# A change to a kernel

A Trainium2 kernel in raw Bass. Each change is traced through the code before it is run; then its result is given, and at the end why.

## The inputs

From the reference program:

~~~python
kernel_name = 'mk_seq_preln_d1_jaxref_r8_92be91'
_drawn_inputs = setup_inputs
def setup_inputs(seed: int=0):
    np.random.seed(seed)
    _w = jnp.asarray
    def _L0_attn_setup():
        import jax, jax.numpy as jnp
        import numpy as np
        B, L, D = (2, 256, 256)
        H, HK = (32, 8)
        HD = D // H
        W = 128
        key = jax.random.key(seed)
        ks = jax.random.split(key, 5)
        s = 1.0 / np.sqrt(D).astype(np.float32)
        return {'x': jax.random.normal(ks[0], (B, L, D), jnp.float32), 'wq': jax.random.normal(ks[1], (D, D), jnp.float32) * s, 'wk': jax.random.normal(ks[2], (D, HK * HD), jnp.float32) * s, 'wv': jax.random.normal(ks[3], (D, HK * HD), jnp.float32) * s, 'wo': jax.random.normal(ks[4], (D, D), jnp.float32) * s}
    _L0_attn_in = _L0_attn_setup()
    def _L0_ffn_setup():
        import jax, jax.numpy as jnp
        import numpy as np
        E, TOPK, H, I, NSH = (8, 2, 256, 640, 2)
        B, S = (2, 128)
        key = jax.random.key(seed)
        ks = jax.random.split(key, 8)
        sc = 0.02
        return {'x': jax.random.normal(ks[0], (B, S, H), dtype=jnp.float32), 'w_router': jax.random.normal(ks[1], (E, H), dtype=jnp.float32), 'wg': jax.random.normal(ks[2], (E, I, H), dtype=jnp.float32) * sc, 'wu': jax.random.normal(ks[3], (E, I, H), dtype=jnp.float32) * sc, 'wd': jax.random.normal(ks[4], (E, H, I), dtype=jnp.float32) * sc, 'sg': jax.random.normal(ks[5], (NSH, I, H), dtype=jnp.float32) * sc, 'su': jax.random.normal(ks[6], (NSH, I, H), dtype=jnp.float32) * sc, 'sd': jax.random.normal(ks[7], (NSH, H, I), dtype=jnp.float32) * sc}
    _L0_ffn_in = _L0_ffn_setup()
    _d = {'L0_attn_x': _L0_attn_in['x'], 'L0_attn_wq': _L0_attn_in['wq'], 'L0_attn_wk': _L0_attn_in['wk'], 'L0_attn_wv': _L0_attn_in['wv'], 'L0_attn_wo': _L0_attn_in['wo'], 'L0_ffn_w_router': _L0_ffn_in['w_router'], 'L0_ffn_wg': _L0_ffn_in['wg'], 'L0_ffn_wu': _L0_ffn_in['wu'], 'L0_ffn_wd': _L0_ffn_in['wd'], 'L0_ffn_sg': _L0_ffn_in['sg'], 'L0_ffn_su': _L0_ffn_in['su'], 'L0_ffn_sd': _L0_ffn_in['sd']}
    _x0 = _d['L0_attn_x']
    _d['L0_attn_x'] = jax.random.normal(jax.random.fold_in(jax.random.key(seed), 1), (2, 1024, 256), dtype=_x0.dtype)
    del _x0
    return _d
def setup_inputs(seed=0):
    import zlib
    import numpy as np
    out = dict(_drawn_inputs(seed))
    spreads = {}
    factors = {'L0_ffn_w_router': 3.41, 'L0_ffn_wg': 2.991, 'L0_ffn_wu': 2.963, 'L0_ffn_wd': 2.961}
    for name, (base, spread) in spreads.items():
        noise = np.random.default_rng([zlib.crc32(name.encode()), seed]).standard_normal(out[name].shape)
        drawn = base * np.exp(spread * noise) if base else spread * noise
        out[name] = jnp.asarray(drawn.astype(out[name].dtype))
    for name, factor in factors.items():
        out[name] = (out[name] * factor).astype(out[name].dtype)
    return out
~~~

## The kernel

This version passes the check below. Parts that the changes do not touch are left out, as marked.

~~~python
from contextlib import ExitStack
import numpy as np
import concourse.bass as bass
from concourse import mybir
P = 128
B, L, D = 2, 1024, 256
T = B * L
NT = T // P
H, KV, HD = 32, 8, 8
REP = H // KV
BAND = 128
E, TOPK, I, NSH = 8, 2, 640, 2
KD = D // P
KI = I // P
NC = 4
CT = T // NC
TPC = CT // P
NG = B * KV
EPS = 1e-5
MASKED = -10000000000.0
LEAST = -88.7
SCALE = 1.0 / float(np.sqrt(np.float32(HD)))
BOUNDED = 40.0
ROUNDING = 1.02
# ... lines 25 to 34 stand in the diff
assert KI * D == BW
WSLOTS = 4
PRODUCTS = ((0, 0), (0, 1), (1, 0))
UP_PRODUCTS = ((0, 0), (1, 0), (0, 1))
ALU = mybir.AluOpType
ACT = mybir.ActivationFunctionType
# ... lines 41 to 47 left out
QC, KT = L // 512, L // P
FIRST = 1
QP, QW = L // (2 * P), 2 * P
RING = 12
BUFS = 3
LAG = 3
def slot_of(e):
    return (e + 2) % WSLOTS
def tiles_of(a):
    masked = [2 * a, 2 * a - 1 if a else 2, 2 * a + 1]
    return masked + [kt for kt in range(KT) if kt not in masked]
UNIT = [(a, kt) for a in range(QP) for kt in tiles_of(a)]
UNITS = len(UNIT)
def source_of(a):
    return a * KT
def below_of(a):
    return a * KT + 1
def own_of(a):
    return a * KT + 2
# ... lines 67 to 92 left out
    order, at = [], [[] for _ in range(UNITS)]
# ... lines 94 to 104 left out
        at[j].sort(key=lambda v: (-v[0], order.index(v[1])))
    return {k: i for i, k in enumerate(order)}, at
VALUE_NO, VALUES_AT = value_order()
# ... lines 108 to 119 left out
def build(nc, x, wq, wk, wv, wo, wr, wexp, wsh, out):
    q_scr = nc.dram_tensor("q_scr", [PARTS, NG, HD, REP * L], BF16).ap()
    k_scr = nc.dram_tensor("k_scr", [PARTS, NG * HD, L], BF16).ap()
    shift_scr = nc.dram_tensor("shift_scr", [NG, SHIFT_ROWS, REP * KT, P], BF16).ap()
# ... lines 124 to 127 left out
    with ctx:
        def sb(name, shape, dt=F32):
            return ctx.enter_context(nc.sbuf_tensor(name, shape, dt))[tuple(slice(None) for _ in shape)]
        def sem(name):
            return ctx.enter_context(nc.semaphore(name))
        xres = sb("xres", [P, NT, D])
        ident = sb("ident", [P, P])
        stats = sb("stats", [P, TPC, 6])
        meanvar = sb("meanvar", [P, TPC, 2])
        rstd = sb("rstd", [P, TPC])
# ... lines 138 to 165 left out
        before = sb("before", [P, P], BF16)
# ... lines 167 to 186 left out
        def carve(n):
            a = arena[:, top[0]:top[0] + n]
            top[0] += n
            assert top[0] <= ARENA, top[0]
            return a
# ... lines 192 to 194 left out
        xn1 = carve(2 * TPC * D).rearrange("p (s t d) -> p s t d", s=2, d=D)
# ... lines 196 to 200 left out
        gkst = carve(L // 2).bitcast(BF16)
        top[0] = WSLOT
        xnc = carve(TPC * D).rearrange("p (t d) -> p t d", d=D)
# ... lines 204 to 206 left out
        assert top[0] <= ring_end
# ... lines 208 to 210 left out
        pos_hot = [xres[:, TPC:3 * TPC, :].rearrange("p t d -> p (t d)").rearrange("p (t q) -> p t q", t=NT),
# ... lines 212 to 217 left out
        wk_sb = carve(KD * KV * HD).rearrange("p (k n) -> p k n", k=KD)
        wv_sb = carve(KD * KV * HD).rearrange("p (k n) -> p k n", k=KD)
        after_w = top[0]
        bandmask = carve((2 * KT - 1) * P)
        maxjunk = carve(2 * L).rearrange("p (s k) -> p s k", s=2)
# ... lines 223 to 226 left out
        assert after_w <= top[0] <= 2 * WSLOT
        raw = at("raw", [P, 2, BW], F32, 2 * WSLOT + top[0])
        carve(2 * BW)
        assert top[0] <= after_masks
        top[0] = after_masks
        vaug = carve(NG * KT * 32).rearrange("p (g t c) -> p g t c", g=NG, t=KT)
        vst = carve(2 * KT * 32).rearrange("p (s t c) -> p s t c", s=2, t=KT)
        qst = carve(2 * REP // 2 * L // 2).bitcast(BF16).rearrange("p (s h q) -> p s h q", s=2, h=REP // 2)
        kst = carve(2 * L // 2).bitcast(BF16).rearrange("p (s k) -> p s k", s=2)
        rowmax = carve(REP * KT)
        headsum = carve(2 * 32 // 2).bitcast(BF16).rearrange("p (w c) -> p w c", w=2)
        squares = carve(2 * 3 * CT // 2).bitcast(BF16).rearrange("p (s m t) -> p s m t", s=2, m=3)
        norms = carve(NC)
# ... lines 240 to 246 stand in the diff
        assert top[0] <= ARENA - QC * 512
        top[0] = ARENA - QC * 512
        osb = carve(QC * 512).rearrange("p (s q) -> p s q", s=QC)
        xsb = xres[:, 0:2, :]
        x2_words = x2T[:, :, :, :].rearrange("p w k t -> p (w k t)")
        xsT = x2_words[:, 0:2 * 2 * D].rearrange("p (s w k t) -> p s w k t", s=2, w=2, k=KD)
# ... lines 253 to 257 left out
        ps = ctx.enter_context(nc.psum_tensor("ps", [P, 8, 512], F32))[:, :, :]
        w_in, const = sem("w_in"), sem("const")
        dve_step, pool_step = sem("dve_step"), sem("pool_step")
        a_xn, a_tp, a_xT, a_proj, a_v, a_vsb = (sem(n) for n in ("a_xn", "a_tp", "a_xT", "a_proj", "a_v", "a_vsb"))
        a_p0, a_rem, a_p1, a_p2 = (sem(n) for n in ("a_p0", "a_rem", "a_p1", "a_p2"))
        qk_stored = [sem("qk_stored0"), sem("qk_stored1")]
        shift_stored = sem("shift_stored")
        m_in, m_scores, m_free, m_t, m_shift = (sem(n) for n in ("m_in", "m_scores", "m_free", "m_t", "m_shift"))
        m_step = sem("m_step")
        st_in = [sem("st_in0"), sem("st_in1")]
        s_ready, s_free, masked, p_free, acc_free = (sem(n) for n in ("s_ready", "s_free", "masked", "p_free", "acc_free"))
        v_staged, merged, keep_ready = sem("v_staged"), sem("merged"), sem("keep_ready")
        o_stored = [sem("o_stored0"), sem("o_stored1")]
        c_in, c_oT, c_proj, c_xn, c_kept, c_tp = (sem(n) for n in ("c_in", "c_oT", "c_proj", "c_xn", "c_kept", "c_tp"))
        c_xT, c_xTc, c_lg, c_lsb = (sem(n) for n in ("c_xT", "c_xTc", "c_lg", "c_lsb"))
        r_exp, r_sel, r_rank, r_hot, r_table, r_tiles, r_index = (sem(n) for n in (
            "r_exp", "r_sel", "r_rank", "r_hot", "r_table", "r_tiles", "r_index"))
        w_raw, w_stored = [sem("w_raw0"), sem("w_raw1")], [sem("w_stored0"), sem("w_stored1")]
        w_hi, w_split, w_ready = sem("w_hi"), sem("w_split"), sem("w_ready")
        w_loaded = [sem(f"w_loaded{n}") for n in range(WSLOTS)]
        c_xlo, s_hi, s_split, e_xlo, e_hThi, r_pos, r_pos_hot, r_place = (sem(n) for n in (
            "c_xlo", "s_hi", "s_split", "e_xlo", "e_hThi", "r_pos", "r_pos_hot", "r_place"))
        s_gu, s_act, s_hid, s_down, s_out = (sem(n) for n in ("s_gu", "s_act", "s_hid", "s_down", "s_out"))
        e_in = [sem("e_in0"), sem("e_in1")]
        e_tx, e_xT, e_gu, e_act, e_hid, e_th, e_hT, e_mm, e_y = (sem(n) for n in (
            "e_tx", "e_xT", "e_gu", "e_act", "e_hid", "e_th", "e_hT", "e_mm", "e_y"))
        row_out = [sem(f"row_out{c}") for c in range(NC)]
        e_added = [sem("e_added0"), sem("e_added1")]
        y_free, now_ix = sem("y_free"), sem("now_ix")
# ... lines 287 to 300 stand in the diff
        QK_STORE = 16 * 3
        STACK_IN = 16 * 2 * PARTS
        PAIR_IN = 2 * (STACK_IN + 16)
        block = ctx.enter_context(nc.Block())
        def wait_apart(eng, what, value):
            eng.wait_ge(what, value)
            eng.sem_inc(apart, 1)
        def layernorm(eng, src, dst, base, n0, xn_done, round_):
            n = n0
            for t in range(TPC):
                nc.vector.bn_stats(stats[:, t, :], src(t)).then_inc(dve_step, 1)
                n += 1
            for t in range(TPC):
                wait_apart(eng, dve_step, base + n0 + t + 1)
                nc.vector.bn_aggr(meanvar[:, t, :], stats[:, t, :]).then_inc(dve_step, 1)
                n += 1
            eng.wait_ge(dve_step, base + n)
            nc.vector.tensor_scalar(rstd[:, :], meanvar[:, :, 1], EPS, None, ALU.add).then_inc(ln_var, 1)
            eng.wait_ge(ln_sd, round_)
            nc.vector.reciprocal(rstd[:, :], rstd[:, :]).then_inc(dve_step, 1)
            n += 1
            eng.wait_ge(dve_step, base + n)
            for t in range(TPC):
                last = nc.vector.tensor_scalar(dst(t), src(t), meanvar[:, t, 0:1], rstd[:, t:t + 1],
                                               ALU.subtract, ALU.mult)
                if t < TPC - 1:
                    last.then_inc(dve_step, 1)
                    n += 1
            last.then_inc(xn_done, 1)
            return n
        LEAST_PAIRS = TOPK * T // P // 2
        def for_pairs(eng, ahead, body):
            pairs = eng.value_load(last_pairs[0:1, 0:1], min_val=LEAST_PAIRS - 2, max_val=NTILE // 2 - 2)
            with eng.Fori(0, LEAST_PAIRS - ahead) as i:
                body(i)
            with eng.Fori(LEAST_PAIRS - ahead, NTILE // 2 - ahead) as i:
                with eng.If(pairs > i + (ahead - 2)):
                    body(i)
            return pairs
        q_rows = q_scr.rearrange("a n d (h l) -> a (n d h) l", l=L)
        def store_parts(eng, c):
            b, qc = divmod(c, QC)
            for m in range(3):
                eng.wait_ge(a_p2, c * 3 + m + 1)
                r0, r = (b * (H * HD) + m * P, P) if m < 2 else (b * (KV * HD), KV * HD)
                rows = (q_rows if m < 2 else k_scr)[:, r0:r0 + r, qc * CT:(qc + 1) * CT]
                eng.dma_start(rows.rearrange("a r t -> r a t"), parts[0:r, qc, m, :, :]).then_inc(qk_stored[qc], 16)
        @block.sync
        def _(sp):
            def load_rows(eng, t0, t1, c):
                eng.dma_start(xres[:, t0:t1, :], x[t0 * P:t1 * P, :].rearrange("(t p) d -> p t d", p=P)) \
                    .then_inc(x_in[c], 16)
            load_rows(sp, 0, TPC // 2, 0)
            for one in (*qk_stored, m_scores, shift_stored, *o_stored, c_proj, c_kept, m_shift, s_hid, s_out, e_xT,
                        e_hid, e_hT, e_y, e_xlo, e_mm, *w_stored, a_vsb, a_normax, c_lsb):
                sp.sem_inc(one, FIRST)
            sp.sem_inc(w_split, 2)
            for c in range(1, NC):
                load_rows(sp, c * TPC, (c + 1) * TPC, c)
            sp.wait_ge(zero_ready, 1)
            for n in range(2):
                sp.dma_start(shift_scr[n * 8:(n + 1) * 8].rearrange("n a r q -> (n a r) q")
                             .rearrange("(p x) q -> p (x q)", p=P),
                             zero.bitcast(BF16)[:, 0:512]).then_inc(shift_stored, 16)
            def load_all_products(n):
                for r in range(PARTS):
                    sp.dma_start(gqst[r * 24:(r + 1) * 24, :, :],
                                 q_scr[:, ds(n, 1)].rearrange("a o d x -> (o d) a x")).then_inc(m_in, 16)
                    sp.dma_start(gkst[r * 24:(r + 1) * 24, :],
                                 k_scr[r, ds(n * HD, HD), :].unsqueeze(1).to_broadcast([HD, PARTS, L])) \
# ... lines 371 to 377 stand in the diff
                            .then_inc(st_in[s], 16)
                        sp.dma_start(kst[r0:r0 + m * HD, s, :],
                                     k_scr[r, ds(n * HD, HD), :].unsqueeze(1).to_broadcast([HD, m, L])) \
                            .then_inc(st_in[s], 16)
                        r0 += m * HD
            for c in range(NC - 1):
                store_parts(sp, c)
                if c == QC - 1:
                    for n in range(QC):
                        sp.wait_ge(qk_stored[n], QK_STORE + FIRST)
                    sp.wait_ge(const, N_CONST)
                    for n in range(2):
                        load_stack(n, n)
# ... lines 391 to 397 stand in the diff
            sp.wait_ge(u_flag, 1)
            with sp.If(sp.value_load(flag[0:1, 0:1], min_val=0, max_val=1) > 0):
                for qc in range(QC):
                    sp.wait_ge(qk_stored[qc], B * QK_STORE + FIRST)
                with sp.Fori(0, NG) as n:
                    sp.wait_ge(m_scores, n * (REP * KT) + FIRST)
                    load_all_products(n)
                    sp.wait_ge(m_shift, n + 1 + FIRST)
                    sp.dma_start(shift_scr[ds(n, 1)].rearrange("o a r q -> r (o a) q"), shift[0:REP * KT, :, :]) \
# ... lines 407 to 425 stand in the diff
            def store_acc(n, qc):
                sp.wait_ge(acc_free, n * QC + (2 + qc + 1))
                for h in range(REP):
                    sp.dma_start(o_scr[qc, ds(n, 1), h, :, :].rearrange("o r t -> (o r) t"),
                                 osb[32 * h:32 * h + 2 * HD, qc, :]).then_inc(o_stored[qc], 16)
# ... lines 431 to 458 left out
            for qc in range(QC):
                sp.wait_ge(qk_stored[qc], B * QK_STORE + FIRST)
# ... lines 461 to 466 left out
            def load_sums(c):
                b, qc = divmod(c, QC)
                for k in range(KD):
                    for part, dst in ((0, numer), (1, denom)):
                        n0 = b * KV + k * (KV // 2)
                        sp.dma_start(dst[:, k, :], o_scr[qc, n0:n0 + KV // 2, :, part * HD:(part + 1) * HD, :]
                                     .rearrange("n h d t -> (n h) d t")).then_inc(c_in, 16)
            sp.wait_ge(o_stored[0], 16 * REP * KV + FIRST)
            load_sums(0)
            group_io(NG - 1, 1, False, False, False)
            for c in range(1, NC):
                b, qc = divmod(c, QC)
                sp.wait_ge(o_stored[qc], 16 * REP * KV * (b + 1) + FIRST)
# ... lines 480 to 482 left out
            for qc in range(QC):
                sp.wait_ge(o_stored[qc], 16 * REP * NG + FIRST)
# ... lines 485 to 494 left out
            def store_rows(c):
                sp.wait_ge(s_out, c * TPC + TPC + FIRST)
                sp.dma_start(out[c * CT:(c + 1) * CT, :].rearrange("(t p) d -> p t d", p=P),
                             xres[:, c * TPC:(c + 1) * TPC, :]).then_inc(row_out[c], 16)
            for c in range(NC - 1):
                store_rows(c)
            sp.wait_ge(c_lsb, NC + FIRST)
            sp.wait_ge(c_kept, 16 * NC + FIRST)
# ... lines 503 to 510 left out
            for e in range(WSLOTS, E):
                tiles = sp.value_load(tile_end[0:1, e - WSLOTS:e - WSLOTS + 1], min_val=0, max_val=NTILE)
                sp.wait_ge(e_mm, tiles + FIRST)
# ... lines 514 to 518 left out
        def _(pool):
# ... lines 520 to 525 left out
            nc.gpsimd.affine_select(out=ident[:, :], in_=ident[:, :], compare_op=ALU.not_equal, fill=1.0, base=0,
                                    pattern=[[-1, P]], channel_multiplier=1).then_inc(ident_ready, 1)
            nc.gpsimd.memset(zero[:, :], 0.0).then_inc(zero_ready, 1)
            pool.wait_ge(zero_ready, 1)
# ... lines 530 to 532 left out
            for w, rows in enumerate((REP * HD, HD)):
                step(nc.gpsimd.affine_select(out=headsum[:, w, :], in_=headsum[:, w, :], compare_op=ALU.is_ge, fill=0.0,
                                             base=0, pattern=[[-rows, 32]], channel_multiplier=1))
                nc.gpsimd.affine_select(out=headsum[:, w, :], in_=headsum[:, w, :], compare_op=ALU.is_ge, fill=0.0,
                                        base=rows - 1, pattern=[[rows, 32]], channel_multiplier=-1) \
                    .then_inc(first_const, 1)
            nc.gpsimd.memset(ones_row[:, :], 1.0).then_inc(const, 1)
            step(nc.gpsimd.memset(before[:, :], 1.0))
            nc.gpsimd.affine_select(out=before[:, :], in_=before[:, :], compare_op=ALU.is_gt, fill=0.0, base=0,
                                    pattern=[[1, P]], channel_multiplier=-1).then_inc(const, 1)
            nc.gpsimd.memset(onesb[:, :], 1.0).then_inc(const, 1)
            nc.gpsimd.iota(steps[:, :], [[1, NTILE]], base=0, channel_multiplier=0,
                           allow_small_or_imprecise_dtypes=True).then_inc(const, 1)
            nc.gpsimd.memset(tile_first[:, :], 1.0).then_inc(const, 1)
            nc.gpsimd.iota(adds_before[:, :].rearrange("p (i a) -> p i a", a=2), [[16, NTILE // 2], [16, 2]], base=0,
                           channel_multiplier=0, allow_small_or_imprecise_dtypes=True).then_inc(const, 1)
            nc.gpsimd.iota(row_no[:, :], [[0, NTILE]], base=0, channel_multiplier=1,
                           allow_small_or_imprecise_dtypes=True).then_inc(const, 1)
            nc.gpsimd.iota(column[:, :], [[1, P]], base=0, channel_multiplier=0,
                           allow_small_or_imprecise_dtypes=True).then_inc(const, 1)
            nc.gpsimd.iota(token_less_T[:, :], [[P, NT]], base=-T, channel_multiplier=1,
                           allow_small_or_imprecise_dtypes=True).then_inc(const, 1)
            nc.gpsimd.iota(tile_starts[:, :], [[P, NTILE + 1]], base=0, channel_multiplier=0,
                           allow_small_or_imprecise_dtypes=True).then_inc(const, 1)
            for p in range(2):
                pool.wait_ge(e_added[p], 16)
            nc.gpsimd.iota(prio[:, :, :], [[0, NT], [-1, E]], base=E, channel_multiplier=0,
                           allow_small_or_imprecise_dtypes=True).then_inc(const, 1)
# ... lines 561 to 566 stand in the diff
                                         base=(KT - 1) * P, pattern=[[-1, wide]], channel_multiplier=1))
            nc.gpsimd.affine_select(out=bandmask[:, :], in_=bandmask[:, :], compare_op=ALU.is_ge, fill=0.0,
                                    base=BAND - (KT - 1) * P, pattern=[[1, wide]], channel_multiplier=-1) \
                .then_inc(band_ready, 1)
            for keep, own in ((keep_own, True), (keep_below, False)):
                step(nc.gpsimd.memset(keep[:, :], 1.0))
# ... lines 573 to 575 left out
            def keep_part(dst, src, own):
                nc.gpsimd.affine_select(
                    out=dst, in_=src, compare_op=ALU.is_ge if own else ALU.is_gt, fill=0.0, base=0,
                    pattern=[[0, REP], [-1 if own else 1, P]], channel_multiplier=1 if own else -1).then_inc(masked, 1)
# ... lines 580 to 612 left out
            def add(j, i, p, n):
# ... lines 614 to 617 left out
                nc.gpsimd.indirect_dma_start(
                    out=out, in_=ysb[:, p, :], in_offset=None, compute_op=ALU.add,
# ... lines 620 to 623 left out
            pool.wait_ge(c_kept, 16 * NC + FIRST)
# ... lines 625 to 632 left out
            for c in range(NC):
                pool.wait_ge(row_out[c], 16)
            def pair_rows(i):
                for p in range(2):
# ... lines 637 to 639 left out
                    add(j, i, p, i * 4 + (p * 2 + 6))
            pairs = for_pairs(pool, 2, pair_rows)
            for j in range(4):
                add(pairs * 2 + j, pairs + j // 2, j % 2, pairs * 4 + (j + 5))
        @block.scalar
        def _(act):
            act.sem_inc(s_free, BUFS)
            def root(n):
                act.wait_ge(ln_var, n)
                nc.scalar.activation(rstd[:, :], rstd[:, :], ACT.Sqrt).then_inc(ln_sd, 1)
            def xT1_out(c):
# ... lines 651 to 667 stand in the diff
                act.dma_start(dst, w.rearrange("(k p) n -> p k n", p=P)).then_inc(w_in, 16)
            root(1)
# ... lines 670 to 680 stand in the diff
            act.wait_ge(const, N_CONST)
# ... lines 682 to 689 stand in the diff
                    back, v = tenant_before(k, SLOT)
                    act.wait_ge(p_free, n * UNITS + (UNITS * (1 - back) + VALUE_NO[v] + 1))
                    act.wait_ge(s_ready, n * UNITS + (k + 1))
                    score = ps[:, 2 * BUF[k]:2 * BUF[k] + 2, :]
                    if k in BY_BANK:
                        for bank in range(2):
# ... lines 696 to 710 left out
            def x2_out(c):
                act.wait_ge(c_tp, c + 1)
                for k in range(KD):
                    nc.scalar.copy(x2T[:, 0, k, ds(c * CT, CT)], ps[:, 6 + k, :]).then_inc(c_xT, 1)
                act.dma_start(xn_scr[ds(c * CT, CT), :].rearrange("(t p) d -> p t d", p=P), xnc).then_inc(c_kept, 16)
            def shared(c):
                for q in range(STEPS):
# ... lines 718 to 722 left out
                    nc.scalar.copy(hsh[:, q % HR, 0, :], hsf[:, q % 2, :]).then_inc(s_hi, 1)
                    for ahead in turned(step, 5):
                        root(ahead + (NC + 1))
                    for ahead in turned(step, 7):
                        x2_out(ahead)
                    if step == EXP_STEP:
                        act.wait_ge(c_lsb, NC + FIRST)
                        nc.scalar.activation(rt[:, 0, :, :], logits[:, :, :], ACT.Exp, scale=-1.0).then_inc(r_exp, 1)
            root(NC + 1)
            x2_out(0)
            for c in range(NC):
                shared(c)
            def xT_out(j, p):
                act.wait_ge(e_tx, j + 1)
                nc.scalar.copy(xsT[:, p, 0], ps[:, 7, 0:D].rearrange("p (k t) -> p k t", k=KD)).then_inc(e_xT, 1)
            def hT_out(j, p):
                act.wait_ge(e_th, j + 1)
                nc.scalar.copy(hidT[:, p, 0].rearrange("p k t -> p (k t)"),
# ... lines 741 to 757 left out
            gate(j + 1, 1)
            hT_out(j + 1, 1)
        @block.vector
        def _(dve):
            dve.sem_inc(m_free, 2)
            dve.sem_inc(a_p1, 3)
# ... lines 764 to 797 stand in the diff
            nc.vector.reduce_max(norm[0:96, :], norms[0:96, :], AX).then_inc(u_norm, 1)
            dve.wait_ge(u_row, 1)
            nc.vector.reduce_max(norm_row[0:1, 0:1], ps[0:1, 7, 0:64], AX)
            nc.vector.reduce_max(norm_row[0:1, 1:2], ps[0:1, 7, 64:96], AX).then_inc(u_step, 1)
            dve.wait_ge(u_step, 1)
            nc.vector.tensor_tensor(norm_row[0:1, 2:3], norm_row[0:1, 0:1], norm_row[0:1, 1:2], ALU.mult) \
                .then_inc(u_step, 1)
            dve.wait_ge(u_step, 2)
            nc.vector.tensor_scalar(norm_row[0:1, 2:3], norm_row[0:1, 2:3], SCALE * SCALE * ROUNDING, 1e30,
                                    ALU.mult, ALU.min).then_inc(u_top, 1)
            dve.wait_ge(u_root, 1)
            nc.vector.tensor_scalar(norm_row[0:1, 4:5], norm_row[0:1, 3:4], BOUNDED, None, ALU.is_le).then_inc(u_step, 1)
            dve.wait_ge(u_step, 3)
            nc.vector.tensor_scalar(flag[0:1, :], norm_row[0:1, 4:5], -1.0, 1.0, ALU.mult, ALU.add).then_inc(u_flag, 1)
            nc.vector.scalar_tensor_tensor(out=norm_row[0:1, 5:6], in0=norm_row[0:1, 3:4], scalar=-1.0 / SCALE,
# ... lines 813 to 822 stand in the diff
                dve.wait_ge(band_ready, 1)
                with dve.Fori(0, NG) as g:
                    for q in range(REP * KT):
                        wait_apart(dve, m_scores, g * (REP * KT) + (q + 1) + FIRST)
                        w0 = (KT - 1 - q % KT) * P
                        nc.vector.tensor_tensor_reduce(
                            out=maxjunk[:, q % 2, :], in0=ps[:, 2 * (q % 2):2 * (q % 2) + 2, :].rearrange("p b n -> p (b n)"),
                            in1=bandmask[:, w0:w0 + L], scale=1.0, scalar=-3.0e38, op0=ALU.add, op1=ALU.max,
                            accum_out=rowmax[:, q:q + 1]).then_inc(m_free, 1)
                    dve.wait_ge(m_t, g + 1)
                    dve.wait_ge(shift_stored, g * 16 + (32 + FIRST))
                    nc.vector.tensor_scalar(shift[0:REP * KT, 0, :], ps[0:REP * KT, 7, 0:P], -1.0, None, ALU.mult) \
                        .then_inc(m_step, 1)
                    dve.wait_ge(m_step, g + 1)
                    nc.vector.scalar_tensor_tensor(out=shift[0:REP * KT, 1, :], in0=ps[0:REP * KT, 7, 0:P], scalar=-1.0,
                                                   in1=shift[0:REP * KT, 0, :], op0=ALU.mult, op1=ALU.subtract) \
                        .then_inc(m_shift, 1)
            def stage_values(g, s):
                nc.vector.tensor_copy(vst[:, s, :, :], vaug[:, ds(g, 1), :, :].rearrange("p o t c -> p (o t) c")) \
                    .then_inc(v_staged, 1)
            def acc_out(g, qc):
                dve.wait_ge(p_free, g * UNITS + (UNITS + (qc + 1) * (UNITS // QC)))
                dve.wait_ge(o_stored[qc], g * (16 * REP) + FIRST)
                nc.vector.tensor_copy(osb[:, qc, :], ps[:, 6 + qc, :]).then_inc(acc_free, 1)
# ... lines 847 to 850 left out
            def merge(into, source, right, keep, banks):
                heads = 2 * (banks.stop - banks.start)
                nc.vector.copy_predicated(half_of(into, right, banks),
                                          keep[:, :].bitcast(I32).unsqueeze(1).to_broadcast([P, heads, P]),
# ... lines 855 to 866 left out
            def split(n, p, into, stored):
# ... lines 868 to 872 left out
                nc.vector.tensor_tensor(lo, raw[:, p, :], hi.bitcast(F32), ALU.subtract).then_inc(w_split, 1)
# ... lines 874 to 909 left out
            def invert(c, i):
# ... lines 911 to 913 left out
                nc.vector.reciprocal(denom[:, :, i * n:(i + 1) * n], denom[:, :, i * n:(i + 1) * n]).then_inc(dve_step, 1)
            def normalize(c):
                dve.wait_ge(dve_step, c * C_DVE + (first_base + INVERT))
                nc.vector.tensor_tensor(numer, numer, denom, ALU.mult).then_inc(c_oT, 1)
            def new_rows(c):
                n = INVERT
                for t in range(TPC):
                    dve.wait_ge(c_proj, c * 2 + (t // 2 + 1 + FIRST))
                    nc.vector.tensor_tensor(x_rows(c, t), x_rows(c, t), ps[:, 6 + t // 2, t % 2 * D:(t % 2 + 1) * D],
                                            ALU.add).then_inc(dve_step, 1)
                    n += 1
                dve.wait_ge(dve_step, c * C_DVE + (first_base + n))
# ... lines 926 to 929 left out
            def xT_copy(c):
                dve.wait_ge(c_tp, c + 1)
                dve.wait_ge(c_xT, c * KD + KD)
                nc.vector.tensor_tensor(x2T[:, 1, :, ds(c * CT, CT)], ps[:, 6:8, :],
                                        x2T[:, 0, :, ds(c * CT, CT)].bitcast(F32), ALU.subtract).then_inc(c_xlo, 1)
# ... lines 935 to 954 left out
            def shared(c, between):
                for q in range(STEPS):
# ... lines 957 to 961 left out
                    nc.vector.tensor_tensor(hsh[:, q % HR, 1, :], hsf[:, q % 2, :], hsh[:, q % HR, 0, :].bitcast(F32),
                                            ALU.subtract).then_inc(s_split, 1)
# ... lines 964 to 968 left out
                for t in range(TPC):
                    nc.vector.tensor_tensor(x_rows(c, t), x_rows(c, t), ps[:, 4 + t // 2, t % 2 * D:(t % 2 + 1) * D],
                                            ALU.add).then_inc(s_out, 1)
# ... lines 972 to 986 left out
            def link(ins):
                count[0] += 1
                ins.then_inc(dve_step, 1)
                dve.wait_ge(dve_step, count[0])
# ... lines 991 to 1049 left out
            def place():
                rank = ps[:, 6, 0:NT * E].rearrange("p (t e) -> p t e", t=NT)
                link(nc.vector.tensor_tensor(pre, pre, first_slot.unsqueeze(1).to_broadcast([P, NT, E]), ALU.add))
                nc.vector.tensor_tensor(pre, pre, rank, ALU.add).then_inc(r_place, 1)
# ... lines 1054 to 1057 left out
            def tiles_first():
# ... lines 1059 to 1062 left out
                nc.vector.scalar_tensor_tensor(out=tile_after[:, :], in0=tile_first[:, :], scalar=16.0, in1=adds_before[:, :],
                                               op0=ALU.mult, op1=ALU.add).then_inc(r_tiles, 1)
                link(nc.vector.tensor_scalar(tile_ef[:, :], tile_ef[:, :], float(E - 1), None, ALU.min))
                nc.vector.tensor_scalar(tile_need[:, :], tile_ef[:, :], 1.0, None, ALU.add).then_inc(r_tiles, 1)
# ... lines 1067 to 1069 left out
                nc.vector.tensor_scalar(last_pairs[:, :], pair_f, -2.0, None, ALU.add).then_inc(r_tiles, 1)
            def tiles_last():
# ... lines 1072 to 1076 left out
                nc.vector.tensor_scalar(tile_slot[:, :], slot_f[:, :], 2.0, None, ALU.add).then_inc(r_tiles, 1)
# ... lines 1078 to 1088 left out
            def slot_values(k):
# ... lines 1090 to 1092 left out
                nc.vector.tensor_tensor(hot[:, :, 1, :], hot[:, :, 1, :], over_tiles(w, NTILE), ALU.mult).then_inc(r_hot, 1)
            def place_rows(k):
# ... lines 1095 to 1097 left out
                else:
                    dve.wait_ge(c_kept, 16 * NC + FIRST)
# ... lines 1100 to 1103 left out
            def slot_table():
# ... lines 1105 to 1109 left out
                nc.vector.tensor_scalar(slot_to[:, :], slot_f[:, :], float(T), None, ALU.add).then_inc(r_index, 1)
                nc.vector.tensor_scalar(slot_from[:, :], ps[:, 6, 0:NTILE], float(T), None, ALU.add).then_inc(r_index, 1)
# ... lines 1112 to 1149 left out
            def xT_low(j, p):
                dve.wait_ge(e_xT, j + 1 + FIRST)
                nc.vector.tensor_tensor(xsT[:, p, 1], ps[:, 7, 0:D].rearrange("p (k t) -> p k t", k=KD),
                                        xsT[:, p, 0].bitcast(F32), ALU.subtract).then_inc(e_xlo, 1)
# ... lines 1154 to 1159 left out
            def y_out(j, p):
                dve.wait_ge(e_mm, j + 1 + FIRST)
                wait_apart(dve, y_free, j + 1)
                nc.vector.tensor_scalar(ysb[:, p, :], ps[:, 6, 0:D], slot_w[:, ds(j, 1)], None, ALU.mult).then_inc(e_y, 1)
# ... lines 1164 to 1181 left out
        def _(pe):
            def transpose_x(c):
                pe.wait_ge(a_xn, c + 1)
# ... lines 1185 to 1192 left out
            pe.wait_ge(ident_ready, 1)
            idle_turns(7, 44)
            transpose_x(0)
            pe.wait_ge(first_const, N_FIRST)
            pe.wait_ge(w_in, 16 * 5)
            for c in range(NC):
                pe.wait_ge(a_xT, c * KD + KD)
                for m in range(3):
                    w = wq_sb[:, :, m * P:(m + 1) * P] if m < 2 else wk_sb
                    r = P if m < 2 else KV * HD
# ... lines 1203 to 1207 left out
                if c + 1 < NC:
                    transpose_x(c + 1)
                pe.wait_ge(a_vsb, c + FIRST)
                for t in range(TPC):
# ... lines 1212 to 1214 left out
                last.then_inc(a_v, 1)
                pe.wait_ge(a_normax, c + FIRST)
                pe.wait_ge(a_sq, c * 3 + 3)
                for m in range(3):
                    last = nc.tensor.matmul(ps[32 * m:32 * m + 32, 6, :], headsum[:, m // 2, :],
                                            squares[:, c % QC, m, :], start=True, stop=True)
                last.then_inc(a_norm, 1)
            pe.wait_ge(u_norm, 1)
            nc.tensor.transpose(ps[0:1, 7, 0:96], norm[0:96, :], ident[0:96, 0:96]).then_inc(u_row, 1)
            pe.wait_ge(u_flag, 2)
            pe.wait_ge(const, N_CONST)
            nc.tensor.matmul(ps[:, 7, 128:129], ones_row[0:1, :], norm_row[0:1, 5:6], start=True, stop=True) \
# ... lines 1227 to 1233 stand in the diff
                        for qt in range(KT):
                            q = h * KT + qt
                            pe.wait_ge(m_free, n * (REP * KT) + (q + 1))
                            for half in range(2):
                                last = nc.tensor.matmul(ps[:, 2 * (q % 2) + half, :], gqst[0:ROWS, h, qt * P:(qt + 1) * P],
                                                        gkst[0:ROWS, half * 512:(half + 1) * 512], start=True, stop=True)
                            last.then_inc(m_scores, 1)
                    pe.wait_ge(m_free, n * (REP * KT) + (REP * KT + 2))
                    pe.wait_ge(m_shift, n + FIRST)
                    nc.tensor.transpose(ps[0:REP * KT, 7, 0:P], rowmax[:, :], ident[:, :]).then_inc(m_t, 1)
                pe.wait_ge(m_shift, NG + FIRST)
            def scores(n, s, turn, k):
# ... lines 1246 to 1254 left out
                for half in range(2):
                    r0 = half * HALF
                    last = nc.tensor.matmul(ps[:, 2 * BUF[k] + half, :], kst[r0:r0 + HALF, s, kt * P:(kt + 1) * P],
                                            qst[r0:r0 + HALF, s, :, a * QW:(a + 1) * QW], start=True, stop=True)
                last.then_inc(s_ready, 1)
            def values(n, s, k):
                a, kt = UNIT[k]
                qc, no = a // 2, VALUE_NO[k]
# ... lines 1263 to 1268 left out
                if no % (UNITS // QC) == 0:
                    pe.wait_ge(acc_free, n * QC + (qc + 1))
                for h in range(REP):
                    last = nc.tensor.matmul(ps[32 * h:32 * h + 32, 6 + qc, a % 2 * QW:(a % 2 + 1) * QW], vst[:, s, kt, :],
                                            prob[:, SLOT[k], h, :], start=(no % KT == 0), stop=(no % KT == KT - 1))
                last.then_inc(p_free, 1)
            def turn_of(n, s, turn, j, before, after):
                ahead = j + LAG
                if ahead < UNITS:
                    scores(n, s, turn, ahead)
                elif after:
                    scores(n + 1, 1 - s, turn + s, ahead - UNITS)
# ... lines 1281 to 1283 left out
                    elif before:
                        values(n - 1, 1 - s, k)
            SPILL = 1 + max(j for j in range(UNITS) if any(back for back, _ in VALUES_AT[j]))
            def group(n, s, turn):
                for j in range(SPILL, UNITS):
# ... lines 1289 to 1299 stand in the diff
            group(NG - 2, 0, NG // 2 - 1)
            for j in range(SPILL, UNITS):
                turn_of(NG - 1, 1, NG // 2 - 1, j, True, False)
            for j in range(SPILL):
                for back, k in VALUES_AT[j]:
                    if back:
                        values(NG - 1, 1, k)
            pe.wait_ge(acc_free, 2 + NG * QC - 1)
            def project(c):
                pe.wait_ge(c_oT, c + 1)
                pe.wait_ge(c_lsb, c + FIRST)
                for t in range(TPC):
                    if c == 0 and t == TPC // 2:
                        pe.wait_ge(acc_free, 2 + NG * QC)
# ... lines 1314 to 1319 left out
            def transpose_rows(c):
                pe.wait_ge(c_xn, c + 1)
                for k in range(KD):
                    for t in range(TPC):
# ... lines 1324 to 1326 left out
            def router(c):
                pe.wait_ge(c_xTc, c + 1)
                for t in range(TPC):
# ... lines 1330 to 1360 left out
            def shared_down(c, q):
                if q == 0:
                    pe.wait_ge(s_out, c * TPC + FIRST)
# ... lines 1364 to 1376 left out
            def routed_xT(j, p, half):
                pe.wait_ge(e_in[p], half * 16 + 16)
# ... lines 1379 to 1465 left out
            pe.wait_ge(s_out, NC * TPC + FIRST)
# ... lines 1467 to 1498 left out
~~~

## The check

Each version is built for the chip and then run in the instruction-level simulator with its race detector on. The run must end, and the outputs must be finite and agree with the reference within bounds. A version can fail by a data race, a semaphore race, a deadlock, NaN or inf, wrong values, a read of memory that it has not written, or a refusal by the build. The simulator fills memory that was never written with NaN and refuses most reads of bytes that still belong to an earlier tile. The race detector takes semaphore waits and drains, with what follows from them, as order. Queue order serves between TensorE's matmuls and transposes, except in the row-tile case below; on another engine it does not order a compute instruction's write after an earlier compute instruction's read, whatever the distance. It also counts as data races, when nothing orders them, two engines on one PSUM bank and 32-partition quadrant, reads included; two matmuls from different row tiles of one tiling mode into one bank and quadrant; and two Pool instructions in which different Q7 cores both read or both write the same 16 partitions, the cores being counted from each operand's start partition. A wait on an engine's compute instruction covers its earlier compute instructions. Most reads of SBUF or PSUM bytes last written under another tensor's name are refused, padding included.

## Change 1, to the kernel above

~~~diff
--- before.py
+++ after.py
@@ -25,10 +25,12 @@
 PARTS = 3
 ROWS = PARTS * PARTS * HD
 SHIFT_ROWS = 2
+FIRST_PART = 1 + SHIFT_ROWS
+TWO_ONES = 1.0 + 0x3F80 / 2.0 ** 23
 PARTNERS = (3, 2, 2)
 PAIR_ROWS = HD * sum(PARTNERS)
 HALF = P // 2
-assert PAIR_ROWS + SHIFT_ROWS <= HALF
+assert PAIR_ROWS + FIRST_PART <= HALF
 NTILE = TOPK * T // P + E
 NSLOT = NTILE * P
 BLOCKS, BW = KD + 1, 2 * I
@@ -240,7 +242,6 @@
         norm = carve(1)
         norm_row = carve(6)
         flag = carve(1).bitcast(I32)
-        shift_fill = carve(512 // 2).bitcast(BF16)
         ones_row = carve(P)
         shift = carve(SHIFT_ROWS * P // 2).bitcast(BF16).rearrange("p (a q) -> p a q", a=SHIFT_ROWS)
         zero = carve(D)
@@ -287,14 +288,15 @@
         shift_low, shift_high = sem("shift_low"), sem("shift_high")
         apart = sem("apart")
         ln_var, ln_sd = sem("ln_var"), sem("ln_sd")
-        first_const, zero_ready, ident_ready, vaug_ready = sem("first_const"), sem("zero_ready"), sem("ident_ready"), sem("vaug_ready")
+        first_const, zero_ready, ident_ready, vaug_ready, qst_zero, qst_ones = (sem(n) for n in (
+            "first_const", "zero_ready", "ident_ready", "vaug_ready", "qst_zero", "qst_ones"))
         x_in = [sem(f"x_in{c}") for c in range(NC)]
-        a_sq, a_norm, u_norm, u_top, u_root, u_row, u_bias, u_flag = (sem(n) for n in (
-            "a_sq", "a_norm", "u_norm", "u_top", "u_root", "u_row", "u_bias", "u_flag"))
+        a_sq, a_norm, u_norm, u_top, u_root, u_row, u_flag = (sem(n) for n in (
+            "a_sq", "a_norm", "u_norm", "u_top", "u_root", "u_row", "u_flag"))
         u_shift, u_step, a_normax = sem("u_shift"), sem("u_step"), sem("a_normax")
         band_ready = sem("band_ready")
         N_FIRST = 3
-        N_CONST = 13
+        N_CONST = 12
         A_LN = 2 * TPC + 1 + TPC - 1
         A_DVE = A_LN
         C_DVE = 4 + TPC + 2 * TPC + 1 + TPC - 1
@@ -371,7 +373,7 @@
                         .then_inc(m_in, 16)
             def load_stack(n, s):
                 for half in range(2):
-                    x0, r0 = half * (REP // 2 * L), half * HALF + SHIFT_ROWS
+                    x0, r0 = half * (REP // 2 * L), half * HALF + FIRST_PART
                     for r, m in enumerate(PARTNERS):
                         sp.dma_start(qst[r0:r0 + m * HD, s, :, :],
                                      q_scr[0:m, ds(n, 1), :, x0:x0 + REP // 2 * L].rearrange("a o d x -> (o d) a x")) \
@@ -391,7 +393,7 @@
             sp.wait_ge(shift_stored, 32 + FIRST)
             def load_shift(n, s):
                 for half in range(2):
-                    r0, n0 = half * HALF, half * (REP // 2 * KT)
+                    r0, n0 = half * HALF + 1, half * (REP // 2 * KT)
                     sp.dma_start(qst[r0:r0 + SHIFT_ROWS, s, :, :],
                                  shift_scr[ds(n, 1), :, n0:n0 + REP // 2 * KT, :]
                                  .rearrange("o a (h t) q -> (o a) h (t q)", h=REP // 2)).then_inc(st_in[s], 16)
@@ -407,19 +409,11 @@
                         .then_inc(shift_stored, 16)
                 sp.wait_ge(shift_stored, 32 + 16 * NG + FIRST)
                 sp.wait_ge(m_scores, NG * REP * KT + FIRST)
-                sp.wait_ge(shift_low, 2)
-                sp.wait_ge(shift_high, 2)
                 load_shift(0, 0)
                 load_shift(1, 1)
             with sp.Else():
                 for s in range(2):
-                    sp.wait_ge(shift_low, s + 1)
-                    sp.wait_ge(shift_high, s + 1)
                     sp.sem_inc(st_in[s], 32)
-                sp.wait_ge(u_bias, 1)
-                sp.dma_start(shift_scr[:, 0].rearrange("n r q -> n (r q)").rearrange("n (y x) -> n y x", x=512),
-                             shift_fill).then_inc(shift_stored, 16)
-                sp.wait_ge(shift_stored, 48 + FIRST)
             def load_pair(n, s):
                 load_stack(n, s)
                 load_shift(n, s)
@@ -561,6 +555,11 @@
             pool.wait_ge(a_xn, 2)
             step(nc.gpsimd.memset(vaug[:, :, :, :], 0.0))
             nc.gpsimd.memset(vaug[:, :, :, HD:2 * HD], 1.0).then_inc(vaug_ready, 1)
+            pool.wait_ge(vaug_ready, 1)
+            pool.wait_ge(qst_zero, 1)
+            for half in range(2):
+                nc.gpsimd.memset(qst[half * HALF:half * HALF + 1, :, :, :].bitcast(F32), TWO_ONES).then_inc(qst_ones, 1)
+                pool.wait_ge(qst_ones, half + 1)
             wide = (2 * KT - 1) * P
             step(nc.gpsimd.memset(bandmask[:, :], MASKED))
             step(nc.gpsimd.affine_select(out=bandmask[:, :], in_=bandmask[:, :], compare_op=ALU.is_gt, fill=0.0,
@@ -651,17 +650,25 @@
                 act.wait_ge(a_tp, c + 1)
                 for k in range(KD):
                     nc.scalar.copy(x1T[:, c % 2, k, :], ps[:, k, :]).then_inc(a_xT, 1)
-            def first_parts(c):
+            def first_parts(c, between):
                 qc = c % QC
                 act.wait_ge(qk_stored[qc], c // QC * QK_STORE + FIRST)
                 for m in range(3):
                     r = P if m < 2 else KV * HD
                     act.wait_ge(a_proj, c * 3 + m + 1)
                     nc.scalar.copy(parts[0:r, qc, m, 0, :], ps[0:r, 2 + m, :]).then_inc(a_p0, 1)
+                    if m == 2:
+                        between()
                     act.wait_ge(a_p0, c * 3 + m + 1)
                     nc.scalar.activation(squares[0:r, qc, m, :], parts[0:r, qc, m, 0, :], ACT.Square).then_inc(a_sq, 1)
                     act.wait_ge(a_rem, c * 3 + m + 1)
                     nc.scalar.copy(parts[0:r, qc, m, 1, :], rem[0:r, qc, m, :]).then_inc(a_p1, 1)
+            def values_out(c):
+                b, qc = divmod(c, QC)
+                act.wait_ge(vaug_ready, 1)
+                act.wait_ge(a_v, c + 1)
+                nc.scalar.copy(vaug[:, b * KV:(b + 1) * KV, qc * TPC:(qc + 1) * TPC, 0:HD],
+                               ps[:, 5, 0:TPC * KV * HD].rearrange("p (t g d) -> p g t d", t=TPC, g=KV)).then_inc(a_vsb, 1)
             act.dma_start(xres[:, TPC // 2:TPC, :], x[TPC // 2 * P:TPC * P, :].rearrange("(t p) d -> p t d", p=P)) \
                 .then_inc(x_in[0], 16)
             for dst, w in ((wq_sb, wq), (wk_sb, wk), (wv_sb, wv), (wo_sb, wo), (wr_sb, wr)):
@@ -670,11 +677,10 @@
             xT1_out(0)
             root(2)
             for c in range(NC):
-                first_parts(c)
-                if c + 1 < NC:
-                    xT1_out(c + 1)
+                first_parts(c, (lambda: xT1_out(c + 1)) if c + 1 < NC else (lambda: None))
                 if c + 2 < NC:
                     root(c + 3)
+                values_out(c)
             store_parts(act, NC - 1)
             act.wait_ge(u_top, 1)
             nc.scalar.activation(norm_row[0:1, 3:4], norm_row[0:1, 2:3], ACT.Sqrt).then_inc(u_root, 1)
@@ -682,8 +688,8 @@
             nc.scalar.activation(exp_of_one[0:1, :], ones_row[0:1, 0:1], ACT.Exp)
             act.wait_ge(u_shift, 1)
             for s in range(2):
-                nc.scalar.copy(qst[HALF:HALF + 1, s, :, :].rearrange("p h q -> p (h q)"),
-                               ps[HALF:HALF + 1, 7, 128:129].to_broadcast([1, REP // 2 * L])).then_inc(shift_high, 1)
+                nc.scalar.copy(kst[HALF:HALF + 1, s, :], ps[HALF:HALF + 1, 7, 128:129].to_broadcast([1, L])) \
+                    .then_inc(shift_high, 1)
             act.sem_inc(p_free, UNITS)
             for n in range(NG):
                 for k in EXP_NO:
@@ -764,34 +770,52 @@
             dve.sem_inc(acc_free, 2)
             dve.sem_inc(y_free, 1)
             nc.vector.memset(squares[KV * HD:P, :, 2, :], 0.0).then_inc(first_const, 1)
-            nc.vector.memset(qst[:, :, :, :].bitcast(F32), 0.0).then_inc(const, 1)
+            nc.vector.memset(qst[:, :, :, :].bitcast(F32), 0.0).then_inc(qst_zero, 1)
             nc.vector.memset(kst[:, :, :], 1.0).then_inc(const, 1)
-            def norm1(c):
-                dve.wait_ge(x_in[c], 16 if c else 32)
-                layernorm(dve, lambda t: xres[:, c * TPC + t, :], lambda t: xn1[:, c % 2, t, :], c * A_LN, 0, a_xn, c + 1)
-            def last_parts(c):
-                b, qc = divmod(c, QC)
+            def rows_of(c, t):
+                return xres[:, c * TPC + t, :]
+            def row_stats(c, tiles):
+                if 0 in tiles:
+                    dve.wait_ge(x_in[c], 16 if c else 32)
+                for t in tiles:
+                    nc.vector.bn_stats(stats[:, t, :], rows_of(c, t)).then_inc(dve_step, 1)
+            def row_variances(c):
+                for t in range(TPC):
+                    wait_apart(dve, dve_step, c * A_LN + t + 1)
+                    nc.vector.bn_aggr(meanvar[:, t, :], stats[:, t, :]).then_inc(dve_step, 1)
+                dve.wait_ge(dve_step, c * A_LN + 2 * TPC)
+                nc.vector.tensor_scalar(rstd[:, :], meanvar[:, :, 1], EPS, None, ALU.add).then_inc(ln_var, 1)
+            def rows_out(c):
+                dve.wait_ge(ln_sd, c + 1)
+                nc.vector.reciprocal(rstd[:, :], rstd[:, :]).then_inc(dve_step, 1)
+                dve.wait_ge(dve_step, c * A_LN + 2 * TPC + 1)
+                for t in range(TPC):
+                    nc.vector.tensor_scalar(xn1[:, c % 2, t, :], rows_of(c, t), meanvar[:, t, 0:1], rstd[:, t:t + 1],
+                                            ALU.subtract, ALU.mult).then_inc(a_xn if t == TPC - 1 else dve_step, 1)
+            def last_parts(c, ahead):
+                qc = c % QC
                 for m in range(3):
                     r = P if m < 2 else KV * HD
                     dve.wait_ge(a_p0, c * 3 + m + 1)
                     nc.vector.tensor_tensor(rem[0:r, qc, m, :], ps[0:r, 2 + m, :], parts[0:r, qc, m, 0, :],
                                             ALU.subtract).then_inc(a_rem, 1)
+                    if ahead and m < 2:
+                        row_stats(c + 2, range(m * TPC // 2, (m + 1) * TPC // 2))
+                    if ahead and m == 2:
+                        row_variances(c + 2)
                     dve.wait_ge(a_p1, c * 3 + (m + 1 + 3))
                     nc.vector.tensor_tensor(parts[0:r, qc, m, 2, :], rem[0:r, qc, m, :], parts[0:r, qc, m, 1, :],
                                             ALU.subtract).then_inc(a_p2, 1)
-                dve.wait_ge(vaug_ready, 1)
-                dve.wait_ge(a_v, c + 1)
-                nc.vector.tensor_copy(vaug[:, b * KV:(b + 1) * KV, qc * TPC:(qc + 1) * TPC, 0:HD],
-                                      ps[:, 5, 0:TPC * KV * HD].rearrange("p (t g d) -> p g t d", t=TPC, g=KV)) \
-                    .then_inc(a_vsb, 1)
+                if ahead:
+                    rows_out(c + 2)
                 dve.wait_ge(a_norm, c + 1)
                 nc.vector.reduce_max(norms[0:96, c:c + 1], ps[0:96, 6, :], AX).then_inc(a_normax, 1)
-            norm1(0)
-            norm1(1)
+            for c in range(2):
+                row_stats(c, range(TPC))
+                row_variances(c)
+                rows_out(c)
             for c in range(NC):
-                last_parts(c)
-                if c + 2 < NC:
-                    norm1(c + 2)
+                last_parts(c, c + 2 < NC)
             dve.wait_ge(a_p2, NC * 3)
             dve.wait_ge(a_normax, NC + FIRST)
             dve.wait_ge(const, N_CONST)
@@ -813,10 +837,7 @@
                                            in1=norm_row[0:1, 4:5], op0=ALU.mult, op1=ALU.mult).then_inc(u_flag, 1)
             dve.wait_ge(u_shift, 1)
             for s in range(2):
-                nc.vector.tensor_copy(qst[0:1, s, :, :].rearrange("p h q -> p (h q)"),
-                                      ps[0:1, 7, 128:129].to_broadcast([1, REP // 2 * L])).then_inc(shift_low, 1)
-            dve.wait_ge(shift_high, 2)
-            nc.vector.tensor_copy(shift_fill, ps[:, 7, 128:129].to_broadcast([P, 512])).then_inc(u_bias, 1)
+                nc.vector.tensor_copy(kst[0:1, s, :], ps[0:1, 7, 128:129].to_broadcast([1, L])).then_inc(shift_low, 1)
             base = NC * A_DVE
             dve.wait_ge(u_flag, 2)
             with dve.If(dve.value_load(flag[0:1, 0:1], min_val=0, max_val=1) > 0):
@@ -1227,7 +1248,8 @@
                 .then_inc(u_shift, 1)
             pe.wait_ge(a_p2, NC * 3)
             with pe.If(pe.value_load(flag[0:1, 0:1], min_val=0, max_val=1) > 0):
-                pe.wait_ge(u_bias, 1)
+                pe.wait_ge(shift_low, 2)
+                pe.wait_ge(shift_high, 2)
                 with pe.Fori(0, NG) as n:
                     pe.wait_ge(m_in, n * STACK_IN + STACK_IN)
                     for h in range(REP):
@@ -1289,11 +1311,15 @@
                     turn_of(n, s, turn, j, True, True)
                 for j in range(SPILL):
                     turn_of(n + 1, 1 - s, turn + s, j, True, True)
+            pe.wait_ge(qst_ones, 2)
+            pe.wait_ge(shift_low, 1)
+            pe.wait_ge(shift_high, 1)
             for k in range(LAG):
                 scores(0, 0, 0, k)
             for j in range(SPILL):
                 turn_of(0, 0, 0, j, False, True)
-            pe.wait_ge(u_bias, 1)
+            pe.wait_ge(shift_low, 2)
+            pe.wait_ge(shift_high, 2)
             with pe.Fori(0, NG // 2 - 1) as it:
                 group(it * 2, 0, it)
                 group(it * 2 + 1, 1, it)
~~~

### Trace

1. The hunks, in order.
- Constants: `FIRST_PART` = 3, `TWO_ONES`; the assert becomes 56 + 3 <= 64.
- `shift_fill` leaves the arena.
- `qst_zero` and `qst_ones` are added, `u_bias` is removed, `N_CONST` goes 13 to 12.
- `load_stack` starts at row half*64+3; `load_shift` at half*64+1.
- SP loses its `shift_low`, `shift_high` and `u_bias` waits, the `shift_fill` DMA and the wait `48 + FIRST`.
- Pool memsets `qst` partitions 0 and 64.
- ACT: `xT1_out(c+1)` moves inside `first_parts`; `values_out` moves from DVE to ACT (bank 5, `vaug`, `a_vsb`); the shift copy goes to `kst[64]`.
- DVE: the `qst` memset signals `qst_zero`; the layernorm is split and interleaved; the shift copy goes to `kst[0]`.
- PE: the `u_bias` waits become `shift_low`, `shift_high` and `qst_ones` waits.

2. Row layout and values. Per half, row 0 has q = 1 and k = shift. Rows 1–2 have q = `shift_scr` rows and k = 1.0 from the `kst` memset. Rows 3–58 are the products; rows 59–63 have q = 0. The fp32 word of `TWO_ONES` is 0x3F800000 with mantissa 0x3F80, so 0x3F803F80, two bf16 ones. In the bounded case `shift_scr` stays zero (two DMAs of 8·2·32·128 = 128·512 elements). In the other case the shift is `-root/SCALE` times `norm_row[4:5]` = 0, so row 0 adds nothing. The score sum equals the old one.

3. `const`. Printed Pool increments: `ones_row`, `before`, `onesb`, `steps`, `tile_first`, `adds_before`, `row_no`, `column`, `token_less_T`, `tile_starts`, `prio` = 11. DVE gave 2 and now gives 1. 13 becomes 12, matching `N_CONST`.

4. Is every `qst` writer ordered after the zeroing? SP waits `const` >= 12 before `load_stack(0,0)`. That count needs the `kst` memset, which DVE issues after the `qst` memset, and a wait on an engine's compute instruction covers its earlier compute ones. Pool waits `qst_zero` >= 1. `load_shift` follows the same SP wait. Pool writes partitions 0 and 64, the DMAs 1–58 and 65–122: disjoint bytes.

5. Pool cores. Both new memsets run on core 0, counted from their start partitions. `pool.wait_ge(vaug_ready, 1)` separates the first from the `vaug` memset. `qst_ones` >= 1 separates the two, and >= 2 precedes the `bandmask` memset. Starts 0 and 64 are quadrant starts, the dtype is fp32, the memory SBUF. PE waits `qst_ones` >= 2 before the first `scores`.

6. `dve_step`. Per chunk: 4 stats, 4 aggregates, 1 reciprocal, 3 outputs = 12 = `A_LN`. For c = 2: stats give 25–28, waits are 25..28, aggregates 29–32, wait 32, reciprocal 33, wait 33, outputs 34–36. c = 3 ends at 48 = `base`. `rem` and `parts` signal other semaphores, so the interleave shifts nothing.

7. Same-engine overwrites on DVE. `bn_stats` of chunk 2 overwrites `stats` read by chunk 1's aggregates; the wait `c*A_LN + 2*TPC` = 20 completed those. `bn_aggr` of chunk 2 overwrites `meanvar`, last read by `rows_out(1)`, whose last instruction signals `a_xn`. The wait for 25 is on a later DVE instruction, so it covers that reader. `rstd` is rewritten after the wait for 32, which covers it too.

8. `xn1` slot 0: does `rows_out(2)` overwrite it after `transpose_x(0)`? DVE waited `a_p0` >= 3; ACT waited `a_proj` >= 3; those matmuls follow the transposes in PE order. For c = 3, `transpose_x(1)` precedes the projections of chunk 1, by the same chain. The overwrite is ordered.

9. Deadlock, c = 0. ACT at m = 2: copy (`a_p0` = 3), then `xT1_out(1)` waits `a_tp` >= 2. PE issues `transpose_x(1)` after the projections, needing `a_xn` >= 2, already given in the prologue. ACT squares, waits `a_rem` >= 3; DVE gives it before `row_variances(2)` (`ln_var` = 3). ACT copies (`a_p1` = 6), runs `root(3)`, and DVE's `rows_out(2)` gets `ln_sd` >= 3. `values_out(0)` needs `a_v` >= 1; PE waits only `a_vsb` >= 1, preset by SP. `vaug_ready` needs `a_xn` >= 2. For c = 1, `a_tp` >= 3 needs `a_xn` >= 3, given before DVE's `a_norm` wait. At c = 2, `a_xn` >= 4 came from `last_parts(1)`; c = 3 has no lookahead. No cycle forms.

10. PSUM banks 0–6. ACT reads banks 0–1 earlier, still behind `a_tp`. PE's next projection into bank 2+m must follow DVE's `rem` read. `a_xT` >= 4 now arrives before `rem` for m = 2 of chunk 0 is known done, where it formerly implied all three. Is bank 4 still guarded? After `a_xT`, PE's order is: projections(c), transposes, values, wait `a_sq` >= 3c+3, norms. `a_sq` = 3 covers `a_rem` >= 2 only. PE then waits `a_vsb` >= c+1 only after projections(c). The preset `dve.sem_inc(a_p1, 3)` with DVE's own offset of 3 is there for a wait one chunk behind, `a_p1` >= c*3+m+1, which fits PE's projection loop; those lines (1203–1207) are left out. `x1T` slot reuse: `xT1_out(c+1)` follows `a_tp` >= c+2, which is after projections(c−1). Bank 5: PE waits `a_vsb` >= c+1, that is `values_out(c-1)` done.

11. `vaug`. ACT writes columns 0:8 after `vaug_ready` and `a_v`. DVE's `stage_values` reads it later. DVE waits `u_root` >= 1, and ACT's `Sqrt` there comes after `values_out(3)`, so that wait covers the copy. PSUM source and SBUF destination with three free dims are legal for ScalarE.

12. Bank 7 and `kst` rows. After `u_shift`, DVE reads partition 0 (quadrant 0) and ACT partition 64 (quadrant 2): different quadrants. The removed all-partition read took its `shift_high` wait with it. The first `scores` read slot 0 after `shift_low`, `shift_high` >= 1. SPILL's turns look ahead by 3 of 32 units, staying in slot 0 while SPILL <= 29; slot 1 comes after the waits for 2. When does PE write bank 7 next? `values` uses bank `6 + a//2`, so 7 only for a >= 2, unit 16 onward. The early SPILL turns carry `before=False` and a = 0, and the waits for 2 follow, where `u_bias` stood. In the If branch the transpose into bank 7 is behind both waits. The `kst` memset precedes ACT's copy through `const` >= 12, and DVE's through its own `const` wait.

13. Removed SP waits. `sem_inc(st_in[s], 32)` now fires right after the flag, possibly while stack DMAs are in flight. The first threshold needs all 192 + 32 = 224 = `PAIR_IN`, so no subset meets it. `load_shift(2, ·)` reads zeros covered by `shift_stored` >= 33. No later wait on `shift_stored` is printed outside the If branch.

14. Weighing. No printed line shows a certain fault: counts, layout and waits agree. The riskiest point is the earlier `a_xT`, which leaves bank 4 to the unprinted projection wait that the `a_p1` preset points to. The riskiest new access, ACT's write of `vaug`, is closed by `dve.wait_ge(u_root, 1)`. The forecast is a pass, with a data race as the likeliest alternative.

Verdict before the run: it passes the check (chance of passing: 77 in 100).

### Result

The version passed the check. It also gave the right result on a Trainium2 chip.

## Why change 1 passed

A near version failed with a data race:

~~~text
RaceCondition: Serialization hazard (Pool instruction with Q7 core 4 writing SBUF partitions 64-79 then Pool instruction with Q7 core 0 writing SBUF partitions 64-79): the earlier instruction is Pool instruction #29 and engine Pool is only synchronized with Pool instructions through #28 when the current instruction issues; two Q7 cores both reading, or both writing, the same 16 SBUF partitions at the same time can corrupt data and hang the Pool engine (seen on trn2 hardware). Make the Pool engine wait for the earlier instruction's completion before it issues the current one.
Earlier instruction:
[cut]
~~~

From that version to this one:

~~~diff
--- before.py
+++ after.py
@@ -289,6 +289,6 @@
         apart = sem("apart")
         ln_var, ln_sd = sem("ln_var"), sem("ln_sd")
-        first_const, zero_ready, ident_ready, vaug_ready, qst_zero = (sem(n) for n in (
-            "first_const", "zero_ready", "ident_ready", "vaug_ready", "qst_zero"))
+        first_const, zero_ready, ident_ready, vaug_ready, qst_zero, qst_ones = (sem(n) for n in (
+            "first_const", "zero_ready", "ident_ready", "vaug_ready", "qst_zero", "qst_ones"))
         x_in = [sem(f"x_in{c}") for c in range(NC)]
         a_sq, a_norm, u_norm, u_top, u_root, u_row, u_flag = (sem(n) for n in (
@@ -297,5 +297,5 @@
         band_ready = sem("band_ready")
         N_FIRST = 3
-        N_CONST = 14
+        N_CONST = 12
         A_LN = 2 * TPC + 1 + TPC - 1
         A_DVE = A_LN
@@ -556,7 +556,9 @@
             step(nc.gpsimd.memset(vaug[:, :, :, :], 0.0))
             nc.gpsimd.memset(vaug[:, :, :, HD:2 * HD], 1.0).then_inc(vaug_ready, 1)
+            pool.wait_ge(vaug_ready, 1)
             pool.wait_ge(qst_zero, 1)
             for half in range(2):
-                nc.gpsimd.memset(qst[half * HALF:half * HALF + 1, :, :, :].bitcast(F32), TWO_ONES).then_inc(const, 1)
+                nc.gpsimd.memset(qst[half * HALF:half * HALF + 1, :, :, :].bitcast(F32), TWO_ONES).then_inc(qst_ones, 1)
+                pool.wait_ge(qst_ones, half + 1)
             wide = (2 * KT - 1) * P
             step(nc.gpsimd.memset(bandmask[:, :], MASKED))
@@ -1310,4 +1312,5 @@
                 for j in range(SPILL):
                     turn_of(n + 1, 1 - s, turn + s, j, True, True)
+            pe.wait_ge(qst_ones, 2)
             pe.wait_ge(shift_low, 1)
             pe.wait_ge(shift_high, 1)
~~~

The easiest place to break was Pool's two new memsets into `qst` partitions 0 and 64. The race detector counts Q7 cores from each operand's start partition, so the one-partition memset at 64 falls to core 0, while the full-height `vaug` memset writes partitions 64–79 with core 4. The near version had no wait on Pool's own instructions there (`qst_zero` comes from DVE). Its message names that conflict: core 4, then core 0, "both writing, the same 16 SBUF partitions". The pair is likely the `vaug[:, :, :, HD:2 * HD]` memset and the `half` = 1 memset; the earlier instruction's text is cut. `pool.wait_ge(vaug_ready, 1)` orders them. `pool.wait_ge(qst_ones, half + 1)` at 2 guards the reverse pair with the `bandmask` memset (not run without it).

The rule comes from the check and the message. The Trainium skill, GPSIMD Engine Reference, confirms that consecutive Pool instructions are no barrier between cores. On trn2 this has been seen to corrupt data and hang the engine, as the message says; the near version was not run on a chip.

The memsets now signal `qst_ones` instead of `const`, so `N_CONST` is 11 Pool + 1 DVE = 12 against the near version's 14, and `pe.wait_ge(qst_ones, 2)` orders the ones before the first `scores`. The passing `before.py` had no Pool instruction starting at partition 64 there.

The trace in hindsight. Step 5 decided it: it counted cores from the start partitions and named `vaug_ready` and `qst_ones` as the separating waits. Step 14 ranked bank 4 and ACT's `vaug` write as the main risks, whereas the near version broke at the Pool memsets. Step 10 rested on the left-out projection loop and a guess from the `a_p1` preset; step 12's bound on SPILL and step 13's shift_stored remark also rested on left-out lines. The run with the race detector on settles those doubts for the check: bank 4 stays guarded despite the earlier `a_xT`, and the early `sem_inc(st_in[s], 32)` meets no wait wrongly.

To carry over. When a change adds a Pool instruction whose operand starts at a partition such as 64, count its Q7 core from that start partition and look for a Pool wait or an explicit drain that covers each earlier Pool instruction before it issues, and one that covers its own completion before each later one, wherever different cores both read or both write the same 16 partitions, even in another tensor.
